# A change to a kernel

A Trainium2 kernel in Tile for eight cores. Each change is traced through the code before it is run; then its result is given, and at the end why.

## The inputs

From the reference program:

~~~python
kernel_name = 'mk_adj_preln_d2_adj_r2_e12f38'
~~~

The reference program's inputs, by name, type and shape, before any split over the cores:

~~~text
x: bfloat16 [10000, 128]
adj: bfloat16 [10000, 10000]
L0_gnn_item_feat: bfloat16 [10000, 128]
L0_gnn_W_item: bfloat16 [128, 128]
L0_gnn_b_item: bfloat16 [128]
L0_gnn_W_user: bfloat16 [128, 128]
L0_gnn_b_user: bfloat16 [128]
L1_gnn_gcn_w: bfloat16 [128, 128]
L1_gnn_gcn_b: bfloat16 [128]
L1_gnn_ln_g: bfloat16 [128]
L1_gnn_ln_b: bfloat16 [128]
L1_gnn_w_in: bfloat16 [128, 512]
L1_gnn_conv_w: bfloat16 [256, 4]
L1_gnn_conv_b: bfloat16 [256]
L1_gnn_w_xp: bfloat16 [256, 40]
L1_gnn_w_dt: bfloat16 [8, 256]
L1_gnn_b_dt: bfloat16 [256]
L1_gnn_A_log: bfloat16 [256, 16]
L1_gnn_D_skip: bfloat16 [256]
L1_gnn_w_out: bfloat16 [256, 128]
~~~

## The kernel

This version passes the check below. Lines that stand in the diff are not repeated here, as marked.

~~~python
import numpy as np
import concourse.bass as bass
from concourse import mybir
BF = mybir.dt.bfloat16
F32 = mybir.dt.float32
ACT = mybir.ActivationFunctionType
ALU = mybir.AluOpType
# ... lines 8 to 25 stand in the diff
    slot = {}
    ld_end = []
    dma = t_dma
    for b in range(4):
        dma += LD
# ... lines 31 to 60 stand in the diff
                t = ld_end[nextb] + 2.0 if nextb < len(ld_end) else 1e9
                if rb == 0:
                    if len(free) >= 5:
                        t = max(t, sorted(free)[4][0])
                    else:
                        ok = False
                if ok:
                    cand.append((max(eng[e], t), 1, t, ("tr", c, rb)))
            if e == "PE":
                if nextp1 < NCH and ("tr", nextp1) in done:
                    t = max(done["tr", nextp1] + .2, h0)
                    cand.append((max(eng[e], t), 1, t, ("p1", nextp1)))
                for (i, m) in p2_left:
                    if ("p1", i) in done and ("H1", 2 * m) in done and ("H1", 2 * m + 1) in done:
                        t = max(done["H1", 2 * m], done["H1", 2 * m + 1], done["p1", i])
                        cand.append((max(eng[e], t), 2, (i, m), ("p2", i, m)))
            if cand:
                first = min(c[0] for c in cand)
                cand = [c for c in cand if c[0] <= first + 1e-9]
                cand.sort(key=lambda c: c[1])
                lo = [c for c in cand if c[1] == cand[0][1]]
                lo.sort(key=lambda c: c[2])
                pick = lo[0]
                if best is None or pick[0] < best[0]:
                    best = (pick[0], e, pick[3])
        t, e, job = best
# ... lines 87 to 95 stand in the diff
                free.sort()
                for m in range(5):
                    slot[c, m] = free.pop(0)[1]
            eng[e] = t + TR
            out.append((t, "tr", (c, rb)))
            nextb += 1
            if len(ld_end) < nb:
                dma = max(dma, eng[e]) + LD
                ld_end.append(dma)
            if rb == 3:
                done["tr", c] = eng[e]
        elif job[0] == "p1":
            c = job[1]
            eng[e] = t + P1
            out.append((t, "p1", c))
            done["p1", c] = eng[e]
            nextp1 += 1
            add(CH, 0, c, max(eng[e] + .2, done.get("h0T", 1e6)))
        else:
            i, m = job[1:]
            eng[e] = t + P2
            out.append((t, "p2", (i, m)))
            p2_left.remove((i, m))
            free.append((eng[e], slot[i, m]))
            p2_cnt[i] += 1
# ... lines 121 to 127 stand in the diff
    adj = ins["adj"]
    pid = nc.partition_id()
    rowbase = nc.snap(pid * W)
    haloexpr = nc.s_assert_within(nc.snap((pid > 0) * (pid * W - 3)), 0, 8747)
    ident_d = nc.inline_tensor(np.eye(128, dtype=np.float32), name="ident_c")
    mk = np.zeros((8, 128, 16), np.float32)
    for c in range(8):
        mk[c, :, 0:8] = (np.arange(8) < c).astype(np.float32)[None, :]
        mk[c, :, 8] = 1.0 if c > 0 else 0.0
    mask_d = nc.inline_tensor(mk, name="mask_c")
    keep_cm = tc.sbuf_pool(name="keep", bufs=1, side="left")
# ... lines 139 to 144 stand in the diff
    pm = pm_cm.__enter__()
    pa_cm = tc.psum_pool(name="pa", bufs=1, side="right", reuse_waits="tile")
    pa = pa_cm.__enter__()
    def misc(shape, dt, name):
        return pm.tile(shape, dt, name=name, tag="misc", bufs=3)
    def load(name, shape, ap, dt=BF, eng=None):
        t = keep.tile(shape, dt, name=name)
        (eng or nc.gpsimd).dma_start(t[:], ap)
        return t
# ... lines 154 to 161 stand in the diff
    identf = keep.tile([128, 128], F32, name="identf")
    nc.scalar.dma_start(identf[:], ident_d[:, :])
    item = stp.tile([128, NCH, 128], BF, name="item", tag="item")
    chunked(item, ins["L0_gnn_item_feat"], nc.sync)
    wi = load("wi", [128, 128], ins["L0_gnn_W_item"][:, :], eng=nc.scalar)
    bi = load("bi", [1, 128], ins["L0_gnn_b_item"][:].unsqueeze(0), eng=nc.scalar)
    xin = stp.tile([128, NCH, 128], BF, name="xin")
    wu = load("wu", [128, 128], ins["L0_gnn_W_user"][:, :], eng=nc.scalar)
    bu_b = load("bu_b", [128, 1], ins["L0_gnn_b_user"][:].rearrange("(p o) -> p o", o=1), eng=nc.scalar)
    bu = keep.tile([128, 1], F32, name="bu")
    nc.vector.tensor_copy(bu[:], bu_b[:])
    An = keep.tile([128, 2, 16], F32, name="An")
    def load_rows(raw, dst_r0, n, row):
        for a in range(4):
            nc.sync.dma_start(
                raw[32 * a + dst_r0: 32 * a + dst_r0 + n, :], adj[bass.ds(row, n), 2500 * a: 2500 * (a + 1)]
            )
# ... lines 179 to 185 stand in the diff
            load_rows(raw, 0, 32, rowbase + r0)
        return raw
    ident = keep.tile([128, 128], BF, name="ident")
    nc.vector.tensor_copy(ident[:], identf[:])
    ones = keep.tile([1, 512], BF, name="ones")
    nc.vector.memset(ones[:], 1.0)
    epst = keep.tile([128, 1], F32, name="epst")
    nc.vector.memset(epst[:], EPS)
    nhalf = keep.tile([128, 1], F32, name="nhalf")
    nc.vector.memset(nhalf[:], -0.5)
    T = tpool.tile([128, NSP, 8, 128, 2], BF, name="T")
    H1 = tpool.tile([128, NCH, 2, 4, 128], BF, name="H1")
    H0 = stp.tile([128, NCH, 2, 4, 128], BF, name="H0")
    mine0 = stp.tile([128, NCH, 128], BF, name="mine0", tag="mine")
    x1 = keep.tile([128, NCH, 128], F32, name="x1")
    hT = keep.tile([128, 3 + W], BF, name="hT")
    p2 = [pa.tile([128, 4, 128], F32, name="p2_%d" % i) for i in range(3)]
    for i in range(3):
        nc.vector.memset(p2[i][:], 0.0)
    def transposed(src, name):
        ps = misc([128, 128], BF, name + "p")
# ... lines 207 to 219 stand in the diff
    cc = coll_cm.__enter__()
    def send(dst, src, sem, pattern, **sizes):
        return cc.remote_dma_broadcast_einops(dst, src, remote_sem=sem, repeat=pattern, sizes=sizes or None)
    sched_cm = tc.manual_schedule(
        engines={mybir.EngineType.PE, mybir.EngineType.DVE, mybir.EngineType.Activation, mybir.EngineType.Pool}
    )
    sched_cm.__enter__()
    wiT = stp.tile([128, 128], BF, name="wiT")
    nc.vector.tensor_copy(wiT[:], transposed(wi[:], "wiT")[:])
    tot = 0
    for k0 in range(0, NCH, 4):
        n = min(4, NCH - k0)
        itp = misc([128, 4, 128], BF, "itp")
        itT = stp.tile([128, 4, 128], BF, name="itT", tag="itT", bufs=2)
        ps = misc([128, 4, 128], F32, "hps")
        for j in range(n):
            nc.tensor.transpose(itp[:, j, :], item[:, k0 + j, :], ident[:])
        nc.vector.tensor_copy(itT[:, 0:n, :], itp[:, 0:n, :])
        for j in range(n):
# ... lines 239 to 247 stand in the diff
    mine1 = stp.tile([128, NCH, 128], BF, name="mine1", tag="mine")
    wuT = stp.tile([128, 128], BF, name="wuT")
    nc.vector.tensor_copy(wuT[:], transposed(wu[:], "wuT")[:])
    late = []
    defer = []
    def later(name, shape, ap):
        t = keep.tile(shape, BF, name=name)
        defer.append((t[:], ap))
        return t
    def f32col(name, ap2d, shape):
        raw = keep.tile(shape, BF, name=name + "_b")
        defer.append((raw[:], ap2d))
        t = keep.tile(shape, F32, name=name)
        late.append((t, raw))
        return t
    mask = keep.tile([128, 16], F32, name="mask")
    defer.append((mask[:], mask_d[bass.ds(pid, 1), :, :].rearrange("o p k -> (o p) k")))
    gw = later("gw", [128, 128], ins["L1_gnn_gcn_w"][:, :])
    gb = later("gb", [1, 128], ins["L1_gnn_gcn_b"][:].unsqueeze(0))
    lg = f32col("lg", ins["L1_gnn_ln_g"][:].rearrange("(p o) -> p o", o=1), [128, 1])
    lb = f32col("lb", ins["L1_gnn_ln_b"][:].rearrange("(p o) -> p o", o=1), [128, 1])
    cb = f32col("cb", ins["L1_gnn_conv_b"][:].rearrange("(s p) -> p s", p=128), [128, 2])
    bdt = f32col("bdt", ins["L1_gnn_b_dt"][:].rearrange("(s p) -> p s", p=128), [128, 2])
    Dk = f32col("Dk", ins["L1_gnn_D_skip"][:].rearrange("(s p) -> p s", p=128), [128, 2])
    Al = f32col("Al", ins["L1_gnn_A_log"][:, :].rearrange("(s p) n -> p s n", p=128), [128, 2, 16])
    w_in = later("w_in", [128, 512], ins["L1_gnn_w_in"][:, :])
    w_xp = later("w_xp", [128, 2, 40], ins["L1_gnn_w_xp"][:, :].rearrange("(s p) f -> p s f", p=128))
    w_dt = later("w_dt", [8, 256], ins["L1_gnn_w_dt"][:, :])
    w_out = later("w_out", [128, 2, 128], ins["L1_gnn_w_out"][:, :].rearrange("(s p) f -> p s f", p=128))
    cwb = stp.tile([128, 1024], BF, name="cwb")
    defer.append((cwb[:], ins["L1_gnn_conv_w"][:, :].rearrange("c k -> (c k)").unsqueeze(0).to_broadcast([128, 1024])))
    wk = keep.tile([128, 4, 256], BF, name="wk")
    lbm = keep.tile([128, 2], F32, name="lbm")
    diagD = keep.tile([128, 2, 128], BF, name="diagD")
    def late_constants():
        for t, raw in late:
            nc.gpsimd.tensor_copy(t[:], raw[:])
        for k in range(4):
            nc.gpsimd.tensor_tensor(
                wk[:, k, :], w_in[:, 0:256], cwb[:].rearrange("p (c k) -> p k c", k=4)[:, k, :], op=ALU.mult
            )
        nc.gpsimd.tensor_tensor(lbm[:, 0:1], lg[:], mask[:, 8:9], op=ALU.mult)
        nc.gpsimd.tensor_tensor(lbm[:, 1:2], lb[:], mask[:, 8:9], op=ALU.mult)
        for s in range(2):
# ... lines 292 to 298 stand in the diff
    nm0 = stp.tile([128, NCH], F32, name="nm0")
    h0 = stp.tile([128, NCH, 128], BF, name="h0", tag="item")
    h0T = stp.tile([128, NCH, 128], BF, name="h0T")
    def do_xs(_):
        for k in range(NCH):
            stats(xin[:, k, :], mv0[:, k, :])
    def do_xr(_):
        nc.scalar.activation(rs0[:], mv0[:, :, 1], ACT.Abs_reciprocal_sqrt, bias=epst[:], scale=1.0)
    def do_xn(_):
        nc.vector.scalar_tensor_tensor(nm0[:], mv0[:, :, 0], -1.0, rs0[:], op0=ALU.mult, op1=ALU.mult)
    def do_xa(_):
        for k in range(NCH):
            nc.scalar.activation(h0[:, k, :], xin[:, k, :], ACT.Relu, bias=nm0[:, k:k + 1], scale=rs0[:, k:k + 1])
    def do_xt(_):
        st["xt"] = []
        for k0 in range(0, NCH, 5):
            tp = misc([128, 5, 128], BF, "h0p")
            for k in range(5):
                nc.tensor.transpose(tp[:, k, :], h0[:, k0 + k, :], ident[:])
            st["xt"].append(tp)
    def do_xd(_):
        for i, tp in enumerate(st["xt"]):
            nc.scalar.copy(
# ... lines 322 to 334 stand in the diff
                rf[:, :, s:s + 16 * nt].rearrange("p R (t q) -> p t R q", q=16),
            )
        if nxt < 4 * NCH:
            raws[divmod(nxt, 4)] = load_block(*divmod(nxt, 4))
    def do_p1(c):
        p1 = pa.tile([128, 128], F32, name="p1", tag="p1", bufs=2)
        for jc in range(NCH):
            for t in range(4):
                for par in range(2):
                    nc.tensor.matmul(
                        p1[:], H0[:, jc, par, t, :], T[:, slot[c, jc // 2], (jc % 2) * 4 + t, :, par],
                        start=(jc == 0 and t == 0 and par == 0), stop=False,
                    )
        st["p1", c] = p1
    def do_relu(c):
        p1 = st.pop(("p1", c))
        nc.tensor.matmul(p1[:], wuT[:], h0T[:, c, :], start=False, stop=True)
        rT = stp.tile([128, 128], BF, name="rT", tag="rT", bufs=2)
        nc.scalar.activation(
            rT[:].rearrange("p (two m) -> p m two", two=2), p1[:].rearrange("p (m two) -> p m two", two=2),
            ACT.Relu, bias=bu[:], scale=1.0,
        )
        st["rT", c] = rT
    def do_xp(c):
        xp = misc([128, 128], F32, "xp")
        nc.tensor.matmul(xp[:], st.pop(("rT", c))[:], ident[:], start=True, stop=False)
# ... lines 361 to 367 stand in the diff
        st["r", c] = rstd(st["mv", c][:, 1:2], 1, "rs1")
# ... lines 369 to 375 stand in the diff
    def do_mn(c):
        nc.scalar.activation(mine1[:, c, :], st["xc", c][:], ACT.Copy, scale=st["r", c][:])
        inc = send(H1[:, c].rearrange("p a b d -> p (a b) d"), mine1[:, c, :], cc.sems[c], "R (e q) d -> S (R q) e d", e=8, q=16)
        cc.wait_inc(cc.sems[c], inc, acquire=[H1[:, c]])
        nc.scalar.copy(x1[:, c, :], st["xp", c][:])
    def do_p2(key):
        ic, m = key
        sl = slot[ic, m]
        dst = p2[ic % 3][:, ic // 3, :]
        for jt in range(8):
            for par in range(2):
                nc.tensor.matmul(
                    dst, H1[:, 2 * m + jt // 4, par, jt % 4, :], T[:, sl, jt, :, par],
# ... lines 389 to 395 stand in the diff
        g = misc([128, 128], F32, "g")
        nc.tensor.matmul(g[:], st["z2", ic][:], gw[:], start=True, stop=False)
# ... lines 398 to 414 stand in the diff
        st["tp", ic] = transposed(st["hn", ic][:], "hn")
# ... lines 416 to 426 stand in the diff
    chunked(xin, ins["x"], nc.sync)
    for (_, nm, key) in order:
        steps[nm](key)
        if (nm, key) == ("mn", 0):
            for dst, src in defer:
# ... lines 432 to 489 stand in the diff
                yp[:, s * W + t0:s * W + t0 + n], diagD[:, s, :], u[s][:, t0:t0 + n],
                start=(n > 286), stop=False, skip_group_check=True,
            )
    def accum(s, lhsT, src, stop):
        for (t0, n) in YT[s]:
            nc.tensor.matmul(
                yp[:, s * W + t0:s * W + t0 + n], lhsT, src[:, t0:t0 + n],
# ... lines 497 to 514 stand in the diff
                hm[:, s], sa[:, :, s * GN:(s + 1) * GN].rearrange("p k n -> p n k"),
                mask[:, 0:8].unsqueeze(1).to_broadcast([128, GN, 8]), op=ALU.mult,
            )
            nc.vector.tensor_tensor(
                Pm[:, s], Sm[:, s, :].unsqueeze(1).to_broadcast([128, GN, 8]),
                An[:, s, n0:n0 + GN].unsqueeze(2).to_broadcast([128, GN, 8]), op=ALU.mult,
            )
        nc.scalar.activation(Pm[:], Pm[:], ACT.Exp)
        nc.vector.memset(Pm[:, :, :, 0:1], 0.0)
        fl = "p s n k -> p (s n k)"
        nc.vector.tensor_tensor_scan(
            hin[:].rearrange(fl), Pm[:].rearrange(fl), hm[:].rearrange(fl), 0.0, op0=ALU.mult, op1=ALU.add
        )
# ... lines 528 to 564 stand in the diff
                waiting = None
        inc = send(st_all[g][:], st_out[:], cc.sems[g], "R p f -> S p R f")
        cc.wait_inc(cc.sems[g], inc, acquire=[st_all[g][:]])
        if waiting:
# ... lines 569 to 575 stand in the diff
    for c in range(NCH):
        o = mm()
        for two in range(2):
            for s in range(2):
                nc.tensor.matmul(
                    o[64 * two:64 * two + 64, 0:128],
# ... lines 582 to 601 stand in the diff
~~~

## The check

Each version is built for the chip and then run in the instruction-level simulator with its race detector on. The run must end, and the outputs must be finite and agree with the reference within bounds. A version can fail by a data race, a semaphore race, a deadlock, NaN or inf, wrong values, a read of memory that it has not written, or a refusal by the build. The simulator fills memory that was never written with NaN and refuses most reads of bytes that still belong to an earlier tile. Tile gives a tile its slot at its first write; tiles of one tag take their slots in the order in which the code first writes them, while other ready work may be reordered; a deadlock over slots is found when the kernel is built.

## Change 1, to the kernel above

~~~diff
--- before.py
+++ after.py
@@ -8,18 +8,19 @@
 GROUPS = [list(range(8))]
 W = 1250
 NCH = 10
-START = [128 * k for k in range(9)] + [1122]
-NSP = 28
+START = [0] + [98 + 128 * k for k in range(9)]
+NSP = 27
+UNITS = 4
 EPS = 1e-5
-PB = [(0, 448), (448, 448), (896, 354)]
+PB = [(0, 482), (482, 384), (866, 384)]
 CARRY = [7, 6, 3]
 def input_shard_spec():
     c8 = ("core_a", "core_b", "hbm")
     return {"x": (c8, None), "L0_gnn_item_feat": (c8, None)}
-def plan(nsp, h0=27.0, t_dma=19.0, lat=4.5):
+def plan(nsp, units, h0=27.0, t_dma=19.0, lat=4.5):
     LD, TR, P1, P2 = 2.1, 1.78, 5.45, 1.07
     nb = 4 * NCH
-    eng = {"PE": 22.0, "DVE": 21.0, "ACT": 22.0}
+    eng = {"PE": 22.0, "DVE": 21.0, "ACT": 22.0, "POOL": 22.0}
     done = {}
     out = []
     free = [(0.0, i) for i in range(nsp)]
@@ -31,30 +32,71 @@
         ld_end.append(dma)
     p2_left = [(i, m) for i in range(NCH) for m in range(5)]
     p2_cnt = [0] * NCH
-    chains = {}
     nextb = 0
     nextp1 = 0
-    pend = {"PE": [], "DVE": [], "ACT": []}
-    CH = [("relu", "ACT", .3), ("xp", "PE", .2), ("st", "DVE", .3), ("rs", "ACT", .22), ("xc", "DVE", .27), ("mn", "ACT", .5)]
-    GC = [("z2", "ACT", .3), ("g", "PE", .2), ("rr", "ACT", .3), ("stg", "DVE", .3), ("rsg", "ACT", .22), ("hn", "DVE", .2),
-          ("tp", "PE", .1), ("ht", "ACT", .3)]
-    XL = [("xs", "DVE", 3.4), ("xr", "ACT", .22), ("xn", "DVE", .1), ("xa", "ACT", 4.0), ("xt", "PE", 1.2), ("xd", "ACT", 1.8)]
+    table = [None]
+    pend = {e: [] for e in eng}
+    CH = [("relu", "ACT", .3), ("xp", "PE", .2), ("st", "DVE", .3), ("rs", "POOL", .8), ("xc", "DVE", .27), ("mn", "ACT", .5)]
+    GC = [("z2", "ACT", .2), ("g", "PE", .2), ("rr", "ACT", .2), ("stg", "DVE", .35), ("rsg", "POOL", .8), ("hn", "DVE", .27),
+          ("tp", "PE", .1), ("ht", "DVE", .3)]
+    XL = [("xs", "DVE", 3.4), ("xr", "POOL", 1.0), ("xn", "DVE", .1), ("xa", "ACT", 4.0), ("xt", "PE", 1.2), ("xd", "ACT", 1.8)]
+    UC = [("cv", "PE", .95), ("u", "ACT", .52, "silu")]
+    ZC = [("zm", "PE", .25), ("sz", "ACT", .45, "silu")]
+    DB = [("dbm", "PE", .5), ("dbc", "DVE", .55)]
+    DTC = [("dtm", "PE", .25), ("dt", "ACT", .52, "sp"), ("v", "DVE", .55)]
+    MU = [("ma", "ACT", .95, "exp"), ("mb", "DVE", .55), ("ms", "DVE", 1.95), ("mh", "DVE", .55)]
+    blocks = [set(range(4)), set(range(7)), set(range(NCH))]
+    opened = set()
+    fin = {}
+    def tick(kind, key, need, t):
+        s = fin.setdefault(kind, {})
+        s[key] = t
+        return all(k in s for k in need)
     def add(seq, idx, key, t):
+        if seq is MU and idx == 3 and key + 2 < units:
+            add(MU, 0, key + 2, t)
         if idx < len(seq):
-            nm, e, d = seq[idx]
+            nm, e, d = seq[idx][:3]
             pend[e].append((t, nm, d, seq, idx, key))
-        elif seq is CH:
+            return
+        if seq is CH:
             done["H1", key] = t + lat
         elif seq is XL:
             done["h0T"] = t
             pend["ACT"] = [(max(t, q[0]) if q[0] < 1e6 else t,) + q[1:] for q in pend["ACT"]]
+        elif seq is GC:
+            tick("gc", key, [], t)
+            for b, need in enumerate(blocks):
+                if b not in opened and need <= set(fin["gc"]):
+                    opened.add(b)
+                    for s in range(2):
+                        add(UC, 0, (b, s), t)
+        elif seq is UC:
+            b = key[0]
+            if tick("uc", key, [(b, 0), (b, 1)], t):
+                add(DB, 0, b, t)
+                for s in range(2):
+                    add(ZC, 0, (b, s), t)
+        elif seq is DB:
+            done["dbc", key] = t
+            for s in range(2):
+                add(DTC, 0, (key, s), t)
+        elif seq is DTC:
+            if key[0] < 2 and tick("dt", key, [(b, s) for b in range(2) for s in range(2)], t):
+                for k in range(min(2, units)):
+                    add(MU, 0, k, max(t, done["dbc", 1] + 3.5))
     add(XL, 0, 0, t_dma + 4 * LD + 4.0)
     while p2_left or any(pend.values()) or nextp1 < NCH:
         best = None
-        for e in ("PE", "DVE", "ACT"):
+        for e in eng:
             cand = []
             for it in pend[e]:
-                cand.append((max(eng[e], it[0]), 0, it[0], ("p", it)))
+                late = 3 if it[3] is MU else 0
+                t = max(eng[e], it[0])
+                spec = it[3][it[4]]
+                if len(spec) > 3 and spec[3] != table[0]:
+                    t += 1.28
+                cand.append((t, late, (it[0], it[5] if late else 0), ("p", it)))
             if e == "DVE" and nextb < nb:
                 c, rb = divmod(nextb, 4)
                 ok = True
@@ -87,9 +129,12 @@
         if job[0] == "p":
             it = job[1]
             pend[e].remove(it)
+            spec = it[3][it[4]]
+            if len(spec) > 3:
+                table[0] = spec[3]
             eng[e] = t + it[2]
             out.append((t, it[1], it[5]))
-            add(it[3], it[4] + 1, it[5], eng[e] + .3)
+            add(it[3], it[4] + 1, it[5], eng[e] + (.1 if it[3] is MU and e == "DVE" else .3))
         elif job[0] == "tr":
             c, rb = job[1:]
             if rb == 0:
@@ -121,7 +166,10 @@
             if p2_cnt[i] == 5:
                 add(GC, 0, i, eng[e] + .2)
     out.sort(key=lambda o: o[0])
-    return out, slot
+    last = [slot[i, m] for i in (9, 8, 7) for m in range(5)]
+    last = list(dict.fromkeys(last + list(range(nsp))))
+    phys = {s: k for k, s in enumerate(last)}
+    return out, {k: phys[s] for k, s in slot.items()}
 def kernel(tc, ins, outs):
     nc = tc.nc
     out = outs[0]
@@ -139,6 +187,9 @@
     keep = keep_cm.__enter__()
     tp_cm = tc.sbuf_pool(name="tp", bufs=1, side="left", reuse_waits="tile")
     tpool = tp_cm.__enter__()
+    dr_cm = tc.tile_pool(name="dr", bufs=1, space=bass.MemoryType.DRAM)
+    dr = dr_cm.__enter__()
+    dbc_d = dr.tile([40, W], BF, name="dbc_d")
     st_cm = tc.sbuf_pool(name="st", bufs=1, side="right", reuse_waits="tile")
     stp = st_cm.__enter__()
     pm_cm = tc.psum_pool(name="pm", bufs=1, side="left")
@@ -154,8 +205,8 @@
     def chunked(t, src, eng):
         for two in range(2):
             sl = slice(64 * two, 64 * two + 64)
-            eng.dma_start(t[sl, 0:9, :], src[0:1152, :].rearrange("(k m two) d -> two m k d", m=64, two=2)[two])
-            eng.dma_start(t[sl, 9, :], src[1122:1250, :].rearrange("(m two) d -> two m d", two=2)[two])
+            eng.dma_start(t[sl, 0, :], src[0:128, :].rearrange("(m two) d -> two m d", two=2)[two])
+            eng.dma_start(t[sl, 1:10, :], src[98:1250, :].rearrange("(k m two) d -> two m k d", m=64, two=2)[two])
     warm = keep.tile([128, 2], F32, name="warm")
     nc.vector.memset(warm[:, 0:1], 1.0)
     nc.scalar.activation(warm[:, 1:2], warm[:, 0:1], ACT.Abs_reciprocal_sqrt)
@@ -179,7 +230,7 @@
     def load_block(c, rb):
         raw = stp.tile([128, 2500], BF, name="raw", tag="raw", bufs=4)
         r0 = START[c] + 32 * rb
-        if c == 9 and rb == 0:
+        if c == 1 and rb == 0:
             load_rows(raw, 0, 3, haloexpr)
             load_rows(raw, 3, 29, rowbase + r0 + 3)
         else:
@@ -207,13 +258,13 @@
         nc.tensor.transpose(ps[:], src, ident[:])
         return ps
     def rstd(mv, n, name):
-        r = stp.tile([128, n], F32, name=name, tag="rstd%d" % n, bufs=3)
-        ve = stp.tile([128, n], F32, name=name + "e", tag="rstde%d" % n, bufs=3)
+        r = keep.tile([128, n], F32, name=name, tag="rstd%d" % n, bufs=3)
+        ve = keep.tile([128, n], F32, name=name + "e", tag="rstde%d" % n, bufs=3)
         nc.gpsimd.tensor_scalar(ve[:], mv, EPS, None, op0=ALU.add)
         nc.gpsimd.tensor_tensor(r[:], ve[:], nhalf[:], op=ALU.pow)
         return r
     def stats(src, mv):
-        st = stp.tile([128, 6], F32, name="bst", tag="bst", bufs=4)
+        st = keep.tile([128, 6], F32, name="bst", tag="bst", bufs=4)
         nc.vector.bn_stats(st[:], src)
         nc.vector.bn_aggr(mv, st[:])
     coll_cm = tc.collective(replica_groups=GROUPS, shared_outs=[H0[:], H1[:]], sems=NCH + 1)
@@ -239,9 +290,9 @@
             nc.tensor.matmul(ps[:, j, :], itT[:, j, :], wiT[:], start=True, stop=False)
             nc.tensor.matmul(ps[:, j, :], ones[:, 0:128], bi[:], start=False, stop=True)
         nc.scalar.copy(mine0[:, k0:k0 + n, :], ps[:, 0:n, :])
-        if k0 + n == NCH:
-            nc.vector.memset(mine0[0:15, 9, :], 0.0)
-            nc.vector.memset(mine0[64:79, 9, :], 0.0)
+        if k0 == 0:
+            nc.vector.memset(mine0[0:15, 1, :], 0.0)
+            nc.vector.memset(mine0[64:79, 1, :], 0.0)
         for j in range(n):
             tot += send(H0[:, k0 + j].rearrange("p a b d -> p (a b) d"), mine0[:, k0 + j, :], cc.sems[NCH], "R (e q) d -> S (R q) e d", e=8, q=16)
     cc.wait_inc(cc.sems[NCH], tot, acquire=[H0[:]])
@@ -292,7 +343,7 @@
             nc.gpsimd.tensor_scalar(diagD[:, s, :], ident[:], Dk[:, s:s + 1], None, op0=ALU.mult)
         nc.scalar.activation(An[:], Al[:], ACT.Exp)
         nc.gpsimd.tensor_scalar(An[:], An[:], -1.0, None, op0=ALU.mult)
-    order, slot = plan(NSP)
+    order, slot = plan(NSP, UNITS)
     st = {}
     mv0 = stp.tile([128, NCH, 2], F32, name="mv0")
     rs0 = stp.tile([128, NCH], F32, name="rs0")
@@ -322,13 +373,112 @@
                 h0T[:, 5 * i:5 * i + 5, :].rearrange("p k (m two) -> p k two m", two=2),
                 tp[:].rearrange("p k (two m) -> p k two m", two=2),
             )
+    flat = T[:].rearrange("p s t i r -> p (s t i r)")
+    base = [15 * 2048]
+    def carve(count, n=W, dt_=BF):
+        res = []
+        for _ in range(count):
+            o = base[0]
+            if dt_ == F32:
+                o += o % 2
+                res.append(flat[:, o:o + 2 * n].bitcast(F32))
+                base[0] = o + 2 * n
+            else:
+                res.append(flat[:, o:o + n])
+                base[0] = o + n
+        assert base[0] <= NSP * 2048, base
+        return res
+    A_ = carve(2, W, F32)
+    B_ = carve(2)
+    Bb_ = carve(2)
+    Cb_ = carve(3)
+    H_ = carve(2)
+    E_ = carve(2)
+    HC_ = carve(4)
+    EC_ = [flat[:, k * W:(k + 1) * W] for k in range(24)]
+    W0 = PB[2][0]
+    def mm():
+        return misc([128, 512], F32, "mm")
+    def do_cv(key):
+        blk, s = key
+        t0, n = PB[blk]
+        q = mm()
+        for k in range(4):
+            nc.tensor.matmul(q[:, 0:n], wk[:, k, s * 128:(s + 1) * 128], hT[:, t0 + k:t0 + k + n], start=(k == 0), stop=(k == 3))
+        st["cv", key] = q
+    def do_u(key):
+        blk, s = key
+        t0, n = PB[blk]
+        nc.scalar.activation(u[s][:, t0:t0 + n], st.pop(("cv", key))[:, 0:n], ACT.Silu, bias=cb[:, s:s + 1], scale=1.0)
+    def do_zm(key):
+        blk, s = key
+        t0, n = PB[blk]
+        q = mm()
+        nc.tensor.matmul(q[:, 0:n], w_in[:, 256 + s * 128:256 + (s + 1) * 128], hT[:, 3 + t0:3 + t0 + n], start=True, stop=True)
+        st["zm", key] = q
+    def do_sz(key):
+        blk, s = key
+        t0, n = PB[blk]
+        nc.scalar.activation(sz[s][:, t0:t0 + n], st.pop(("zm", key))[:, 0:n], ACT.Silu)
+    def do_dbm(blk):
+        t0, n = PB[blk]
+        q = mm()
+        for s in range(2):
+            nc.tensor.matmul(q[0:40, 0:n], w_xp[:, s, :], u[s][:, t0:t0 + n], start=(s == 0), stop=(s == 1))
+        st["dbm", blk] = q
+    def do_dbc(blk):
+        t0, n = PB[blk]
+        nc.vector.tensor_copy(dbc[:, t0:t0 + n], st.pop(("dbm", blk))[0:40, 0:n])
+        nc.sync.dma_start(dbc_d[:, t0:t0 + n], dbc[:, t0:t0 + n])
+        if blk:
+            c0, c1 = (0, W0) if blk == 1 else (W0, W)
+            for n_ in range(UNITS // 2):
+                for dst, row in ((Bb_[n_], 8 + n_), (Cb_[n_], 24 + n_)):
+                    nc.sync.dma_start(dst[:, c0:c1], dbc_d[row:row + 1, c0:c1].to_broadcast([128, c1 - c0]))
+    def do_dtm(key):
+        blk, s = key
+        t0, n = PB[blk]
+        q = mm()
+        nc.tensor.matmul(q[:, 0:n], w_dt[:, s * 128:(s + 1) * 128], dbc[0:8, t0:t0 + n], start=True, stop=True)
+        st["dtm", key] = q
+    def do_dt(key):
+        blk, s = key
+        t0, n = PB[blk]
+        nc.scalar.activation(dt[s][:, t0:t0 + n], st.pop(("dtm", key))[:, 0:n], ACT.Softplus, bias=bdt[:, s:s + 1], scale=1.0)
+    def do_v(key):
+        blk, s = key
+        t0, n = PB[blk]
+        nc.vector.tensor_tensor(v[s][:, t0:t0 + n], dt[s][:, t0:t0 + n], u[s][:, t0:t0 + n], op=ALU.mult)
+    def unit_a(k, c0, c1):
+        n_, s = divmod(k, 2)
+        nc.scalar.activation(A_[k % 2][:, c0:c1], dt[s][:, c0:c1], ACT.Exp, scale=An[:, s, n_:n_ + 1])
+    def unit_b(k, c0, c1):
+        n_, s = divmod(k, 2)
+        nc.vector.tensor_tensor(B_[k % 2][:, c0:c1], v[s][:, c0:c1], Bb_[n_ % 2][:, c0:c1], op=ALU.mult)
+    def unit_h(k):
+        return (H_ + E_)[k] if k < UNITS else H_[k % 2]
+    def unit_s(k, c0, c1):
+        h = unit_h(k)
+        nc.vector.tensor_tensor_scan(
+            h[:, c0:c1], A_[k % 2][:, c0:c1], B_[k % 2][:, c0:c1], h[:, c0 - 1:c0] if c0 else 0.0, op0=ALU.mult, op1=ALU.add
+        )
+    def unit_hc(k, c0, c1):
+        nc.vector.tensor_tensor(HC_[k % 4][:, c0:c1], unit_h(k)[:, c0:c1], Cb_[(k // 2) % 3][:, c0:c1], op=ALU.mult)
+    def do_ma(k):
+        unit_a(k, 0, W0)
+    def do_mb(k):
+        unit_b(k, 0, W0)
+    def do_ms(k):
+        unit_s(k, 0, W0)
+    def do_mh(k):
+        unit_hc(k, 0, W0)
     raws = {}
     def do_tr(key):
         c, rb = key
         raw = raws.pop(key)
         nxt = 4 * c + rb + 4
         rf = raw[:].bitcast(F32).rearrange("p (R x) -> p R x", R=2)
-        for m, j0, nt, s in [(0, 0, 8, 0), (1, 0, 8, 128), (2, 0, 8, 256), (3, 0, 8, 384), (4, 0, 4, 512), (4, 4, 4, 561)]:
+        for m, j0, nt, s in [(0, 0, 4, 0), (0, 4, 4, 49), (1, 0, 8, 113), (2, 0, 8, 241), (3, 0, 8, 369), (4, 0, 8, 497)]:
             o = T[:, slot[c, m]].bitcast(F32).rearrange("p t i r -> p t (i r)")
             nc.vector.transpose(
                 o[:, j0:j0 + nt, 32 * rb:32 * (rb + 1)],
@@ -361,7 +511,7 @@
         nc.tensor.matmul(xp[:], ident[:], xin[:, c, :], start=False, stop=True)
         st["xp", c] = xp
     def do_st(c):
-        mv = stp.tile([128, 2], F32, name="mv", tag="mv", bufs=4)
+        mv = keep.tile([128, 2], F32, name="mv", tag="mv", bufs=4)
         stats(st["xp", c][:], mv[:])
         st["mv", c] = mv
     def do_rs(c):
@@ -369,7 +519,7 @@
     def do_xc(c):
         xc = stp.tile([128, 128], F32, name="xc", tag="xc", bufs=2)
         nc.vector.tensor_scalar(xc[:], st["xp", c][:], st["mv", c][:, 0:1], 0.0, op0=ALU.subtract, op1=ALU.max)
-        if c == 9:
+        if c == 1:
             nc.vector.memset(xc[0:15, :], 0.0)
             nc.vector.memset(xc[64:79, :], 0.0)
         st["xc", c] = xc
@@ -389,7 +539,7 @@
                     start=False, stop=(m == 4 and jt == 7 and par == 1), skip_group_check=True,
                 )
     def do_z2(ic):
-        z2 = stp.tile([128, 128], BF, name="z2", tag="z2", bufs=3)
+        z2 = keep.tile([128, 128], BF, name="z2", tag="z2", bufs=3)
         nc.scalar.copy(z2[:], p2[ic % 3][:, ic // 3, :])
         st["z2", ic] = z2
     def do_g(ic):
@@ -398,17 +548,17 @@
         nc.tensor.matmul(g[:], ones[:, 0:128], gb[:], start=False, stop=True)
         st["g", ic] = g
     def do_rr(ic):
-        rr = stp.tile([128, 128], F32, name="rr", tag="rr", bufs=3)
+        rr = keep.tile([128, 128], F32, name="rr", tag="rr", bufs=3)
         nc.scalar.activation(rr[:], st["g", ic][:], ACT.Relu)
         st["rr", ic] = rr
     def do_stg(ic):
-        mv = stp.tile([128, 2], F32, name="mvg", tag="mv", bufs=4)
+        mv = keep.tile([128, 2], F32, name="mvg", tag="mv", bufs=4)
         stats(st["rr", ic][:], mv[:])
         st["mvg", ic] = mv
     def do_rsg(ic):
         st["rg", ic] = rstd(st["mvg", ic][:, 1:2], 1, "rsg")
     def do_hn(ic):
-        hn = stp.tile([128, 128], BF, name="hn", tag="hn", bufs=3)
+        hn = keep.tile([128, 128], BF, name="hn", tag="hn", bufs=3)
         nc.vector.tensor_scalar(hn[:], st["rr", ic][:], st["mvg", ic][:, 0:1], st["rg", ic][:], op0=ALU.subtract, op1=ALU.mult)
         st["hn", ic] = hn
     def do_tp(ic):
@@ -416,11 +566,11 @@
     def do_ht(ic):
         tp = st["tp", ic]
         lo = 0
-        if ic == 9:
+        if ic == 1:
             nc.vector.tensor_scalar(hT[:, 0:3], tp[:, 0:3], lbm[:, 0:1], lbm[:, 1:2], op0=ALU.mult, op1=ALU.add)
             lo = 30
         r0 = 3 + START[ic]
-        nc.scalar.activation(hT[:, r0 + lo:r0 + 128], tp[:, lo:128], ACT.Identity, bias=lb[:], scale=lg[:])
+        nc.vector.tensor_scalar(hT[:, r0 + lo:r0 + 128], tp[:, lo:128], lg[:], lb[:], op0=ALU.mult, op1=ALU.add)
     steps = {k[3:]: f for k, f in list(locals().items()) if k.startswith("do_")}
     for b in range(4):
         raws[divmod(b, 4)] = load_block(*divmod(b, 4))
@@ -432,58 +582,26 @@
                 nc.gpsimd.dma_start(dst, src)
         if (nm, key) == ("mn", 2):
             late_constants()
+        if (nm, key) == ("mn", 9):
+            st_cm.__exit__(None, None, None)
+            pr_cm = tc.sbuf_pool(name="pr", bufs=1, side="right", reuse_waits="tile")
+            pr = pr_cm.__enter__()
+            u = [pr.tile([128, W], BF, name="u%d" % s) for s in range(2)]
+            sz = [pr.tile([128, W], BF, name="sz%d" % s) for s in range(2)]
+            dt = [pr.tile([128, W], F32, name="dt%d" % s) for s in range(2)]
+            S = [pr.tile([128, W], F32, name="S%d" % s) for s in range(2)]
+            v = [pr.tile([128, W], BF, name="v%d" % s) for s in range(2)]
+            dbc = pr.tile([40, W], BF, name="dbc")
+            ecx = pr.tile([128, 6, W], BF, name="ecx")
+            st_all = [pr.tile([128, 8, 2 * g + 2], F32, name="st_all%d" % i) for i, g in enumerate(CARRY)]
     sched_cm.__exit__(None, None, None)
     coll_cm.__exit__(None, None, None)
     pa_cm.__exit__(None, None, None)
-    st_cm.__exit__(None, None, None)
-    tp_cm.__exit__(None, None, None)
-    pr_cm = tc.sbuf_pool(name="pr", bufs=1, side="right", reuse_waits="tile")
-    pr = pr_cm.__enter__()
-    sb_cm = tc.sbuf_pool(name="ph2", bufs=1, side="left", reuse_waits="tile")
-    sb = sb_cm.__enter__()
-    dr_cm = tc.tile_pool(name="dr", bufs=1, space=bass.MemoryType.DRAM)
-    dr = dr_cm.__enter__()
     ps_cm = tc.psum_pool(name="ps", bufs=1, side="right", reuse_waits="tile")
     ps_ = ps_cm.__enter__()
-    u = [pr.tile([128, W], BF, name="u%d" % s) for s in range(2)]
-    sz = [pr.tile([128, W], BF, name="sz%d" % s) for s in range(2)]
-    dt = [pr.tile([128, W], F32, name="dt%d" % s) for s in range(2)]
-    S = [pr.tile([128, W], F32, name="S%d" % s) for s in range(2)]
-    v = [pr.tile([128, W], BF, name="v%d" % s) for s in range(2)]
-    dbc = pr.tile([40, W], BF, name="dbc")
-    dbc_d = dr.tile([40, W], BF, name="dbc_d")
-    onesf = pr.tile([128, 448], BF, name="onesf")
-    nc.gpsimd.memset(onesf[:], 1.0)
     yp = ps_.tile([128, 2560], F32, name="yp")
     nc.vector.memset(yp[:, 1024:1536], 0.0)
     YT = [[(0, 512), (512, 512), (1024, 226)], [(0, 286), (286, 512), (798, 452)]]
-    def mm():
-        return misc([128, 512], F32, "mm")
-    for (t0, n) in PB:
-        for s in range(2):
-            q = mm()
-            for k in range(4):
-                nc.tensor.matmul(q[:, 0:n], wk[:, k, s * 128:(s + 1) * 128], hT[:, t0 + k:t0 + k + n], start=(k == 0), stop=(k == 3))
-            nc.scalar.activation(u[s][:, t0:t0 + n], q[:, 0:n], ACT.Silu, bias=cb[:, s:s + 1], scale=1.0)
-        q = mm()
-        for s in range(2):
-            nc.tensor.matmul(q[0:40, 0:n], w_xp[:, s, :], u[s][:, t0:t0 + n], start=(s == 0), stop=(s == 1))
-        nc.vector.tensor_copy(dbc[:, t0:t0 + n], q[0:40, 0:n])
-        nc.sync.dma_start(dbc_d[:, t0:t0 + n], dbc[:, t0:t0 + n])
-        for s in range(2):
-            q = mm()
-            nc.tensor.matmul(q[:, 0:n], w_in[:, 256 + s * 128:256 + (s + 1) * 128], hT[:, 3 + t0:3 + t0 + n], start=True, stop=True)
-            nc.scalar.activation(sz[s][:, t0:t0 + n], q[:, 0:n], ACT.Silu)
-        for s in range(2):
-            q = mm()
-            nc.tensor.matmul(q[:, 0:n], w_dt[:, s * 128:(s + 1) * 128], dbc[0:8, t0:t0 + n], start=True, stop=True)
-            nc.scalar.activation(dt[s][:, t0:t0 + n], q[:, 0:n], ACT.Softplus, bias=bdt[:, s:s + 1], scale=1.0)
-        for s in range(2):
-            nc.vector.tensor_tensor(v[s][:, t0:t0 + n], dt[s][:, t0:t0 + n], u[s][:, t0:t0 + n], op=ALU.mult)
-            nc.vector.tensor_tensor_scan(
-                S[s][:, t0:t0 + n], onesf[:, 0:n], dt[s][:, t0:t0 + n],
-                0.0 if t0 == 0 else S[s][:, t0 - 1:t0], op0=ALU.mult, op1=ALU.add,
-            )
     for s in range(2):
         for (t0, n) in YT[s]:
             nc.tensor.matmul(
@@ -497,18 +615,17 @@
                 start=False, stop=stop, skip_group_check=True,
             )
     EC = {}
-    st_all = [sb.tile([128, 8, 2 * g + 2], F32, name="st_all%d" % i) for i, g in enumerate(CARRY)]
-    fa = sb.tile([128, NCH, 8, 128], BF, name="fa")
+    fa = H1[:].rearrange("p c a b d -> p c (a b) d")
     coll_cm = tc.collective(
-        replica_groups=GROUPS, shared_outs=[t[:] for t in st_all] + [fa[:]], sems=len(CARRY) + NCH
+        replica_groups=GROUPS, shared_outs=[t[:] for t in st_all] + [H1[:]], sems=len(CARRY) + NCH
     )
     cc = coll_cm.__enter__()
     def carry(g, n0, GN):
         sa = st_all[g]
-        hm = sb.tile([128, 2, GN, 8], F32, name="hm%d" % g)
-        Pm = sb.tile([128, 2, GN, 8], F32, name="Pm%d" % g)
-        Sm = sb.tile([128, 2, 8], F32, name="Sm%d" % g)
-        hin = sb.tile([128, 2, GN, 8], F32, name="hin%d" % g)
+        hm = pr.tile([128, 2, GN, 8], F32, name="hm%d" % g)
+        Pm = pr.tile([128, 2, GN, 8], F32, name="Pm%d" % g)
+        Sm = pr.tile([128, 2, 8], F32, name="Sm%d" % g)
+        hin = pr.tile([128, 2, GN, 8], F32, name="hin%d" % g)
         for s in range(2):
             nc.vector.tensor_tensor(Sm[:, s, :], sa[:, :, 2 * GN + s], mask[:, 0:8], op=ALU.mult)
             nc.vector.tensor_tensor(
@@ -528,37 +645,49 @@
         for j in range(GN):
             n_ = n0 + j
             for s in range(2):
-                dg = sb.tile([128, 128], BF, name="dg", tag="dg", bufs=4)
+                dg = pr.tile([128, 128], BF, name="dg", tag="dg", bufs=4)
                 nc.vector.tensor_scalar(dg[:], ident[:], hin[:, s, j, 7:8], None, op0=ALU.mult)
                 accum(s, dg[:], EC[n_, s], n_ == 15)
+    def unit_e(k):
+        n_, s = divmod(k, 2)
+        e = E_[k % 2]
+        nc.scalar.activation(e, S[s][:], ACT.Exp, scale=An[:, s, n_:n_ + 1])
+        EC[n_, s] = EC_[k] if k < 24 else (ecx[:, k - 24] if k < 30 else u[k - 30][:])
+        nc.gpsimd.tensor_tensor(EC[n_, s], e, Cb_[n_ % 3], op=ALU.mult)
+    st_outs = [pr.tile([128, 2 * g + 2], F32, name="st_out%d" % i) for i, g in enumerate(CARRY)]
+    def unit_end(k, g, col):
+        nc.gpsimd.tensor_copy(st_outs[g][:, col:col + 1], unit_h(k)[:, W - 1:W])
+    for k in range(UNITS):
+        n_, s = divmod(k, 2)
+        unit_a(k, W0, W)
+        unit_b(k, W0, W)
+        unit_s(k, W0, W)
+        unit_hc(k, W0, W)
+        unit_end(k, 0, s * CARRY[0] + n_)
+        accum(s, ident[:], HC_[k % 4], False)
+    for s in range(2):
+        nc.vector.tensor_tensor_scan(S[s][:], dt[s][:], dt[s][:], 0.0, op0=ALU.add, op1=ALU.max)
+        for g, GN in enumerate(CARRY):
+            nc.vector.tensor_copy(st_outs[g][:, 2 * GN + s:2 * GN + s + 1], S[s][:, W - 1:W])
     waiting = None
     n_ = 0
     for g, GN in enumerate(CARRY):
         n0 = n_
-        st_out = sb.tile([128, 2 * GN + 2], F32, name="st_out%d" % g)
-        for s in range(2):
-            nc.vector.tensor_copy(st_out[:, 2 * GN + s:2 * GN + s + 1], S[s][:, W - 1:W])
+        st_out = st_outs[g]
         for j in range(GN):
-            Bb = sb.tile([128, W], BF, name="Bb", tag="Bb", bufs=2)
-            nc.sync.dma_start(Bb[:], dbc_d[8 + n_:9 + n_, :].to_broadcast([128, W]))
-            Cb = sb.tile([128, W], BF, name="Cb", tag="Cb", bufs=3)
-            nc.sync.dma_start(Cb[:], dbc_d[24 + n_:25 + n_, :].to_broadcast([128, W]))
+            if 2 * n_ >= UNITS:
+                nc.sync.dma_start(Bb_[n_ % 2], dbc_d[8 + n_:9 + n_, :].to_broadcast([128, W]))
+                nc.sync.dma_start(Cb_[n_ % 3], dbc_d[24 + n_:25 + n_, :].to_broadcast([128, W]))
             for s in range(2):
-                a = sb.tile([128, W], F32, name="a", tag="a", bufs=2)
-                nc.scalar.activation(a[:], dt[s][:], ACT.Exp, scale=An[:, s, n_:n_ + 1])
-                b = sb.tile([128, W], BF, name="b", tag="b", bufs=2)
-                nc.vector.tensor_tensor(b[:], v[s][:], Bb[:], op=ALU.mult)
-                h = sb.tile([128, W], BF, name="h", tag="h", bufs=2)
-                nc.vector.tensor_tensor_scan(h[:], a[:], b[:], 0.0, op0=ALU.mult, op1=ALU.add)
-                nc.gpsimd.tensor_copy(st_out[:, s * GN + j:s * GN + j + 1], h[:, W - 1:W])
-                hc = sb.tile([128, W], BF, name="hc", tag="hc", bufs=3)
-                nc.vector.tensor_tensor(hc[:], h[:], Cb[:], op=ALU.mult)
-                accum(s, ident[:], hc, False)
-                e = sb.tile([128, W], BF, name="e", tag="e", bufs=2)
-                nc.scalar.activation(e[:], S[s][:], ACT.Exp, scale=An[:, s, n_:n_ + 1])
-                ec = sb.tile([128, W], BF, name="ec", tag="ec%d_%d" % (n_, s), bufs=1)
-                nc.gpsimd.tensor_tensor(ec[:], e[:], Cb[:], op=ALU.mult)
-                EC[n_, s] = ec
+                k = 2 * n_ + s
+                if k >= UNITS:
+                    unit_a(k, 0, W)
+                    unit_b(k, 0, W)
+                    unit_s(k, 0, W)
+                    unit_hc(k, 0, W)
+                    unit_end(k, g, s * GN + j)
+                    accum(s, ident[:], HC_[k % 4], False)
+                unit_e(k)
             n_ += 1
             if waiting and j == 2:
                 carry(*waiting)
@@ -569,7 +698,7 @@
             carry(*waiting)
         waiting = (g, n0, GN)
     carry(*waiting)
-    ysb = [sb.tile([128, W], BF, name="ysb%d" % s, tag="ec0_%d" % s) for s in range(2)]
+    ysb = [B_[0], B_[1]]
     for s in range(2):
         for (t0, n) in YT[s]:
             nc.vector.tensor_tensor(ysb[s][:, t0:t0 + n], yp[:, s * W + t0:s * W + t0 + n], sz[s][:, t0:t0 + n], op=ALU.mult)
@@ -582,20 +711,20 @@
                     ysb[s][:, START[c]:START[c] + 128].rearrange("p (m two) -> p two m", two=2)[:, two, :],
                     w_out[:, s, :], start=(s == 0), stop=(s == 1),
                 )
-        fo = sb.tile([128, 128], BF, name="fo%d" % c)
+        fo = pr.tile([128, 128], BF, name="fo%d" % c, tag="fo", bufs=4)
         nc.vector.tensor_tensor(fo[:], o[:, 0:128], x1[:, c, :], op=ALU.add)
         sem = cc.sems[len(CARRY) + c]
         inc = send(fa[:, c], fo[:], sem, "R p f -> S p R f")
         cc.wait_inc(sem, inc, acquire=[fa[:, c]])
     for c in range(NCH):
-        lo = 15 if c == 9 else 0
+        lo = 15 if c == 1 else 0
         dst = out[:, :].rearrange("(R w) d -> w R d", R=8)[START[c]:START[c] + 128].rearrange("(m two) R d -> two m R d", two=2)
         for two in range(2):
             nc.sync.dma_start(dst[two, lo:64], fa[64 * two + lo:64 * two + 64, c])
     coll_cm.__exit__(None, None, None)
     ps_cm.__exit__(None, None, None)
+    pr_cm.__exit__(None, None, None)
     dr_cm.__exit__(None, None, None)
-    sb_cm.__exit__(None, None, None)
-    pr_cm.__exit__(None, None, None)
     pm_cm.__exit__(None, None, None)
+    tp_cm.__exit__(None, None, None)
     keep_cm.__exit__(None, None, None)
~~~

### Trace

1. Hunks in order, without judgement.
 - Constants: `START`, `NSP=27`, `UNITS=4`, `PB`.
 - `plan`: engine POOL, chains UC/ZC/DB/DTC/MU, table penalty 1.28, slot renumbering to `phys`.
 - Pools: `dr`/`dbc_d` opened early.
 - `chunked`, `load_block`, `mine0`/`xc` memsets and `lo`: overlap moves from chunk 9 to chunk 1.
 - `rstd`, `bst`, `mv`, `z2`, `rr`, `hn` move from `stp` to `keep`.
 - `carve` over T from element 15*2048; `EC_` over T's start; new `do_cv`…`do_mh`.
 - `do_tr`: column starts. `do_ht`: ScalarE to VectorE.
 - At `("mn", 9)`: `st` closes, `pr` opens.
 - Tail: `fa` aliases H1, `S` scan add/max, split units, `ysb = B_`, `fo` with 4 buffers, pool exits.

2. Geometry. `START` is 0, 98, 226, …, 1122, and 1122+128=1250. Chunk 1 repeats rows 98..127, which is 15 pairs, matching the memsets at 0:15 and 64:79. The first memset runs at `k0 == 0`, whose trip copies chunks 0..3, so chunk 1 is zeroed before its send. `src[98:1250]` is 1152 = 9*128 rows. Transpose starts in pairs: 0, 49 (=98/2), 113, 241, 369, 497; the last ends at 625 = 1250/2. All agree.

3. Halo. Raw rows 0..2 of chunk 1 carry the previous core's rows. `do_ht(1)` writes `hT[:, 0:3]` and then from 3+98+30=131. `do_ht(0)` writes 3..130. No gap or overlap. Block 0 reads hT columns up to 484; chunks 0..3 end at row 482, column 485. Block 1 ends at 866 = 738+128, chunk 6. These are the sets in `blocks`. The VectorE form multiplies by `lg` and adds `lb`, two fp32 pointer scalars with one PSUM tensor, which is legal.

4. Names. Is `u` or `dbc` read before it exists? GC(i) needs `p2_cnt[i] == 5`, hence (i,4), hence H1 of chunk 9, which is `mn(9)` plus 4.5. Every `do_u`, `do_dbc` and `do_ma` therefore follows the assignment. After `mn(9)`, the printed steps use z2, rr, hn, mv, bst and rstd, now in `keep`. H0, xin and raw have their last readers in p1, xp and tr, all earlier. Freed `stp` bytes, including `mine1` still being sent, wait for their accessors on reuse. H0 is a shared output of the still open first collective, but its arrivals were waited for on `cc.sems[NCH]`. Whether the builder objects cannot be seen in the printed lines.

5. Carved region. A_ 5000, B_ 2500, Bb_ 2500, Cb_ 3750, H_ 2500, E_ 2500, HC_ 5000 give 23750 elements; 12*2048 = 24576 are available. The base 30720 is even, so the F32 views are aligned. `EC_` reaches 24*1250 = 30000, below 30720. Can a transpose or p2 still touch slots 15..26? Chunks 7, 8 and 9 use at most 15 slots, numbered first. The first carved write is `do_dbc(1)`, after block 1, whose set is chunks 0..6 fully reduced. The aliasing is clean.

6. Units. MU(k+2) is added when ms(k) has ended, so A_[k%2] and B_[k%2] are overwritten after their scan. Four prefixes sit in H_0, H_1, E_0, E_1; the tail resumes each from `h[:, 865:866]`, a bf16 [P,1] operand. The Trainium skill's page on DVE scalar operands has it read at its own dtype. Bb_[0..1] and Cb_[0..1] get columns 0:866 at block 1 and 866:1250 at block 2, so all of 0:1250 is written. `unit_e(0)` overwrites E_0 only in the main loop, after the tail has read it. Cb_0 is reloaded at n_=3, after `unit_e(0)` and `unit_e(1)`. `EC` units 30 and 31 go to `u`, whose last printed readers are the earlier diagonal matmuls and v.

7. The S scan computes max(dt+state, dt). With softplus dt≥0 and state≥0, it is the cumulative sum.

8. Deadlock over `misc`, 3 slots. Taking H1(9) as time 0, a rough hand run with p2 every 1.37 opens block 0 near 11. PE order: cv(0,0), cv(0,1), tp5, g8, tp6, (9,0), tp7, cv(1,0), cv(1,1). On ACT the silu penalty puts rr8 before u(0,0), u(0,1), u(1,0), u(1,1). Two slots are held by cv(0,*), the third cycles: g8 takes tp5's slot after ht5 on DVE, tp6 takes g8's after rr8, tp7 follows ht6, cv(1,0) follows ht7. cv(1,1) waits for u(0,0), which needs only rr8, fed by earlier PE work. No cycle arises if any free slot may be taken. Strict rotation would give g8 the slot of cv(0,0) and close one, but slots come from a free pool.

9. Later, dtm(0,0), dtm(0,1), dtm(1,0) fill three slots. dtm(1,1) waits for dt(0,0), behind sz(1,1), whose zm is earlier on PE. tp9 waits for another dt. Block 2: zm(2,*) may stay held while ma runs, but ma needs nothing from PE. For `mv` (4) and `rr` (3) about two tiles are live. No cycle is visible; real plan times could shift slightly.

10. Space, in bytes.
 - T 110592 and H1 20480: 131072.
 - `keep`, printed tiles padded to 32: about 19904.
 - `pr`: u, sz, v 15000; dt, S 20000; dbc 2500; ecx 15000; st_all 1216; carry tiles about 3264; dg 1024; st_outs 152; fo 1024: 59180, plus about 300 padding.
 - Total near 210456 against about 208 KiB (224−16 KiB, by the skill's SBUF page). It fits by about 2.4 KB, hidden tiles aside.
 - The `stp` set is near 57100, smaller than `pr`.
 - PSUM: 3 misc + 5 yp = 8 banks, as with p2 and p1 before.

11. Second collective. `fa` is H1 viewed as [128,10,8,128]; H1 is listed in `shared_outs`, so peers' writes await readiness, and the local p2 reads precede it. `ysb` in B_ follows the last scan. Each output row is written once, with `lo` 15 on chunk 1.

12. Weighing. No certain fault was found. The riskiest new accesses are the carved writes into T, closed by `need <= set(fin["gc"])` with the `phys` numbering. Remaining doubt is the misc slot order, the thin space margin and closing `st` inside the collective. A pass is expected.

Verdict before the run: it passes the check (chance of passing: 75 in 100).

### Result

The version passed the check.

## Why change 1 passed

A near version read memory that it had not written, or went out of bounds:

~~~text
concourse.bass_interp.WorkerFailure: Worker process crashed during simulation: 1 (exit code 1), 2 (exit code 1), 3 (exit code 1), 4 (exit code 1), 5 (exit code 1), 6 (exit code 1), 7 (exit code 1), 8 (exit code 1)
Worker 1 raised RuntimeError: Attempt to read data for sbuf tensor hT_219 (id: 25) accessed memory that's partially uninitialized
(The other workers' errors are in this exception's `raised`, and on stderr.)
~~~

From that version to this one (the hunks that bear on the fault; 8 others are left out):

~~~diff
--- before.py
+++ after.py
@@ -9,9 +9,9 @@
 W = 1250
 NCH = 10
-START = [128 * k for k in range(9)] + [1122]
+START = [0] + [98 + 128 * k for k in range(9)]
 NSP = 27
 UNITS = 4
 EPS = 1e-5
-PB = [(0, 448), (448, 448), (896, 354)]
+PB = [(0, 482), (482, 384), (866, 384)]
 CARRY = [7, 6, 3]
 def input_shard_spec():
@@ -229,5 +231,5 @@
         raw = stp.tile([128, 2500], BF, name="raw", tag="raw", bufs=4)
         r0 = START[c] + 32 * rb
-        if c == 9 and rb == 0:
+        if c == 1 and rb == 0:
             load_rows(raw, 0, 3, haloexpr)
             load_rows(raw, 3, 29, rowbase + r0 + 3)
@@ -565,5 +567,5 @@
         tp = st["tp", ic]
         lo = 0
-        if ic == 9:
+        if ic == 1:
             nc.vector.tensor_scalar(hT[:, 0:3], tp[:, 0:3], lbm[:, 0:1], lbm[:, 1:2], op0=ALU.mult, op1=ALU.add)
             lo = 30
~~~

It could most easily have broken at the three halo columns of `hT`. `do_cv` for block 0 reads `hT[:, t0 + k:t0 + k + n]` with `t0 = 0`, so from column 0. `plan` opens that block once `set(range(4))` has finished, before the last chunks. Columns 0:3 have one printed writer, the halo arm of `do_ht`.

In the near version that arm was `if ic == 9`, and the halo rows came with `if c == 9 and rb == 0`, so the first convolution was issued ahead of the writer. Its other columns were covered: 448 rows need columns up to 450, and chunks 0..3 filled 3..514. The message names `hT_219` as "partially uninitialized" and gives no range; columns 0:3 are the only ones block 0 reads that chunks 0..3 had not written.

Here the overlap chunk is 1: `START` puts it at row 98, `load_block` and `do_ht` test for 1, and chunk 1 belongs to `set(range(4))`. The new `PB` fits too: block 0 reads columns 0..484, chunks 0..3 write 0..484; block 1 ends at 866 = 738 + 128, the end of chunk 6. The deciding rule is in line with the check and the message: for these reads of `hT`, the writer must come earlier in the emitted order, since a read of memory that the kernel has not written is refused.

On a chip. No chip run of this version is shown, and a pass in the simulator leaves that open.

The trace in hindsight. Step 3 decided it: it found the writer of `hT[:, 0:3]`, the columns each block reads and the sets in `blocks`. Step 12 nevertheless named the carved writes into T as the riskiest access.

One figure is false. Step 4 says "`mn(9)` plus 4.5"; the plan adds `.3` at the end of `mn` and then `lat`, so 4.8 after its end. The order it argues for still holds.

Steps 8 and 9 were a rough hand run and left the slot question open; step 10 left hidden tiles aside, and its byte sums recount to 210456. The pass settles, for the builder and simulator, the slot order, the space and the closing of `st` inside the open collective.

To carry over. When a consumer is moved ahead to start after a subset of chunks, list every column it reads, halo included, and check that the chunk writing each one is in that subset.
